# A change to a kernel

A Trainium2 kernel in Tile for eight cores. Each change is traced through the code before it is run; then its result is given, and at the end why.

## The inputs

From the reference program:

~~~python
kernel_name = 'mk_macaron_d1_jaxref_r4_a3cb0b'
~~~

The reference program's inputs, by name, type and shape, before any split over the cores:

~~~text
L0_attn_x: bfloat16 [2, 2048, 256]
L0_attn_Wq: bfloat16 [256, 256]
L0_attn_bq: bfloat16 [256]
L0_attn_Wk: bfloat16 [256, 1024]
L0_attn_bk: bfloat16 [1024]
L0_attn_Wv: bfloat16 [256, 1024]
L0_attn_bv: bfloat16 [1024]
L0_attn_Wo: bfloat16 [1024, 256]
L0_attn_bo: bfloat16 [256]
L0_attn_Wc: bfloat16 [16, 64]
L0_ffn_W_r: bfloat16 [256, 256]
L0_ffn_W_k: bfloat16 [256, 256]
L0_ffn_W_v: bfloat16 [256, 256]
L0_ffn_mu_r: bfloat16 [256]
L0_ffn_mu_k: bfloat16 [256]
~~~

## The kernel

This version passes the check below.

~~~python
import numpy as np
from concourse import bass, mybir
bf16 = mybir.dt.bfloat16
f32 = mybir.dt.float32
AF = mybir.ActivationFunctionType
OP = mybir.AluOpType
ALL = ("core_a", "core_b", "hbm")
G8 = [list(range(8))]
EPS = 1e-5
def input_shard_spec():
    return {
        "L0_attn_x": ("core_a", None, None),
        "L0_attn_Wq": (None, ALL),
        "L0_attn_bq": (ALL,),
        "L0_attn_Wk": (None, ALL),
        "L0_attn_bk": (ALL,),
        "L0_attn_Wv": (None, ALL),
    }
def _select_table():
    t = np.zeros((8, 32, 8), np.float32)
    for c in range(8):
        b, r = divmod(c, 4)
        for i in range(4):
            k = 4 * i + r - 1
            if k >= 0:
                t[c, k, i] = 1.0
                t[c, 8 * (k // 4) + 4 * b + k % 4, 4 + i] = 1.0
    return t
def kernel(tc, ins, outs):
    nc = tc.nc
    x = ins["L0_attn_x"]
    W = {k: ins["L0_ffn_W_" + k] for k in "rkv"}
    table = nc.inline_tensor(_select_table(), name="halo_select")
    from contextlib import ExitStack
    with ExitStack() as es:
        cst = es.enter_context(tc.sbuf_pool(name="cst", bufs=1))
        sm = es.enter_context(tc.sbuf_pool(name="sm", bufs=8))
        wk = es.enter_context(tc.sbuf_pool(name="wk", bufs=4))
        pp = es.enter_context(tc.sbuf_pool(name="pp", bufs=4))
        ps_s = es.enter_context(tc.psum_pool(name="ps_s", bufs=2))
        ps_a = es.enter_context(tc.psum_pool(name="ps_a", bufs=1))
        ps_o = es.enter_context(tc.psum_pool(name="ps_o", bufs=2))
        es.enter_context(tc.manual_schedule())
        def const(shape, dt, name):
            return cst.tile(shape, dt, name=name)
        wld = {k: const([128, 2, 256], bf16, "wld_" + k) for k in "rkv"}
        xb = const([128, 4, 256], bf16, "xb")
        xh = const([16, 256], bf16, "xh")
        sel32 = const([32, 8], f32, "sel32")
        mu = const([128, 2, 2], bf16, "mu")
        wq = const([128, 2, 32], bf16, "wq")
        wc = const([32, 128], bf16, "wc")
        bq = const([32, 1], bf16, "bq")
        bk = const([128, 1], bf16, "bk")
        wkk = const([128, 2, 128], bf16, "wkk")
        wv = const([128, 2, 128], bf16, "wv")
        wo = const([128, 8, 256], bf16, "wo")
        bv = const([128, 8], bf16, "bv")
        bo = const([128, 256], bf16, "bo")
        xa = [const([128, 8, 256], bf16, f"xa{i}") for i in range(4)]
        yr = [const([128, 8, 128], bf16, f"yr{i}") for i in range(4)]
        og = [const([128, 8, 256], bf16, f"og{i}") for i in range(4)]
        hal = const([32, 256], bf16, "hal")
        V = [[const([128, 4, 2, 65], bf16, f"v{b}{i}") for i in range(4)] for b in range(2)]
        ident = const([128, 128], bf16, "ident")
        mhalf = const([128, 4], f32, "mhalf")
        dummy = const([128, 1], f32, "dummy")
        nc.vector.memset(ident[:], 1.0)
        nc.vector.memset(mhalf[:], -0.5)
        pid = nc.sync.partition_id()
        rr = nc.sync.snap(pid % 4) if hasattr(nc.sync, "snap") else pid % 4
        xv = x[0].rearrange("(i q p) f -> q p i f", i=4, q=4, p=128)
        nc.sync.dma_start(out=xb[:, 0, :], in_=xv[bass.ds(rr, 1), :, 0, :].rearrange("o p f -> (o p) f"))
        nc.scalar.dma_start(out=xh[:], in_=x[0].rearrange("(k p) f -> k p f", p=128)[:, 127, :])
        nc.scalar.dma_start(out=wld["k"][:], in_=W["k"].rearrange("(a p) c -> p a c", p=128))
        nc.gpsimd.dma_start(out=mu[:, 0, :], in_=ins["L0_ffn_mu_r"].rearrange("(a p) -> p a", p=128))
        nc.gpsimd.dma_start(out=mu[:, 1, :], in_=ins["L0_ffn_mu_k"].rearrange("(a p) -> p a", p=128))
        nc.scalar.dma_start(out=wld["r"][:], in_=W["r"].rearrange("(a p) c -> p a c", p=128))
        nc.sync.dma_start(out=sel32[:], in_=table[bass.ds(pid, 1), :, :].rearrange("o p f -> (o p) f"))
        nc.sync.dma_start(out=xb[:, 1:4, :], in_=xv[bass.ds(rr, 1), :, 1:4, :].rearrange("o p i f -> (o p) i f"))
        nc.sync.dma_start(out=wld["v"][:], in_=W["v"].rearrange("(a p) c -> p a c", p=128))
        nc.gpsimd.affine_select(out=ident[:], in_=ident[:], pattern=[[-1, 128]], compare_op=OP.is_equal,
                                fill=0.0, base=0, channel_multiplier=1)
        nc.gpsimd.memset(wc[:], 0.0)
        nc.scalar.activation(dummy[:], mhalf[:, 0:1], AF.Exp)
        nc.sync.dma_start(out=wq[:], in_=ins["L0_attn_Wq"].rearrange("(a p) c -> p a c", p=128))
        nc.sync.dma_start(out=wc[0:16, 0:64], in_=ins["L0_attn_Wc"][:, :])
        nc.sync.dma_start(out=wc[16:32, 64:128], in_=ins["L0_attn_Wc"][:, :])
        nc.sync.dma_start(out=bq[:], in_=ins["L0_attn_bq"].rearrange("(p o) -> p o", o=1))
        nc.sync.dma_start(out=bk[:], in_=ins["L0_attn_bk"].rearrange("(p o) -> p o", o=1))
        nc.sync.dma_start(out=wkk[:], in_=ins["L0_attn_Wk"].rearrange("(a p) c -> p a c", p=128))
        nc.sync.dma_start(out=wv[:], in_=ins["L0_attn_Wv"].rearrange("(a p) c -> p a c", p=128))
        nc.sync.dma_start(out=wo[:], in_=ins["L0_attn_Wo"].rearrange("(a p) c -> p a c", p=128))
        nc.sync.dma_start(out=bv[:], in_=ins["L0_attn_bv"].rearrange("(a p) -> p a", p=128))
        nc.sync.dma_start(out=bo[:], in_=ins["L0_attn_bo"][:].partition_broadcast(128))
        cc = es.enter_context(tc.collective(
            replica_groups=G8, sems=16,
            shared_outs=[t[:] for t in xa + yr + og] + [hal[:]]))
        sems = list(cc.sems)
        def bcast(dst, src, **kw):
            s = sems.pop(0)
            inc = cc.remote_dma_broadcast_einops(dst, src, remote_sem=s, **kw)
            cc.wait_inc(s, inc, acquire=[dst])
        def ln_stats(src, n):
            st = sm.tile([n, 6], f32, name="st", tag="st")
            nc.vector.bn_stats(st[:], src)
            mv = sm.tile([n, 2], f32, name="mv", tag="mv")
            nc.vector.bn_aggr(mv[:], st[:])
            ve = sm.tile([n, 1], f32, name="ve", tag="ve")
            nc.vector.tensor_scalar(ve[:], mv[:, 1:2], EPS, None, op0=OP.add)
            rs = sm.tile([n, 1], f32, name="rs", tag="rs")
            nc.gpsimd.tensor_tensor(rs[:], ve[:], mhalf[:n, 0:1], op=OP.pow)
            return mv, rs
        def ln_apply(src, dst, st):
            nc.vector.tensor_scalar(dst, src, st[0][:, 0:1], st[1][:], op0=OP.subtract, op1=OP.mult)
        def transposed(src, dst):
            pt = ps_o.tile([128, 2, 128], bf16, tag="o", name="ptx")
            for ct in range(2):
                nc.tensor.transpose(pt[:, ct, :], src[:, ct * 128:(ct + 1) * 128], ident[:])
            nc.vector.tensor_copy(dst, pt[:])
        wT = {}
        def ffn(xt, resid, out, halo=None):
            pk = ps_o.tile([128, 2, 128], f32, tag="o", name="pk")
            for s in range(2):
                if s == 1 and halo is not None:
                    halo()
                    yield 0.1
                for jt in range(2):
                    for ct in range(2):
                        nc.tensor.matmul(pk[:, jt, :], lhsT=wT["k"][s][:, ct, jt * 128:(jt + 1) * 128],
                                         rhs=xt[:, ct, 1 - s:129 - s], start=(s == 0 and jt == 0 and ct == 0),
                                         stop=(s == 1 and ct == 1), skip_group_check=True)
            rk = wk.tile([128, 2, 128], bf16, name="rk", tag="rk")
            nc.vector.tensor_scalar(rk[:], pk[:], 0.0, None, op0=OP.max)
            pr = ps_o.tile([128, 256], f32, tag="o", name="pr")
            n = 0
            for s in range(2):
                for ct in range(2):
                    nc.tensor.matmul(pr[:], lhsT=xt[:, ct, 1 - s:129 - s], rhs=wT["r"][s][:, ct, :],
                                     start=(n == 0), stop=(n == 3))
                    n += 1
            k2 = wk.tile([128, 2, 128], bf16, name="k2", tag="k2")
            nc.vector.tensor_tensor(k2[:], rk[:], rk[:], op=OP.mult)
            yield 1.0
            th = wk.tile([128, 256], f32, name="th", tag="th")
            nc.scalar.activation(th[:], pr[:], AF.Tanh, scale=0.5)
            pv = ps_o.tile([128, 256], f32, tag="o", name="pv")
            for jt in range(2):
                nc.tensor.matmul(pv[:], lhsT=k2[:, jt, :], rhs=wT["v"][:, jt, :], start=(jt == 0), stop=(jt == 1))
            u = wk.tile([128, 256], f32, name="u", tag="u")
            nc.vector.scalar_tensor_tensor(u[:], th[:], 1.0, pv[:], op0=OP.add, op1=OP.mult)
            nc.vector.tensor_tensor(out, u[:], resid, op=OP.add)
            yield 0.3
        xnh = const([16, 256], bf16, "xnh")
        xt1 = [const([128, 2, 129], bf16, f"xt1_{i}") for i in range(4)]
        x1 = [const([128, 256], f32, f"x1_{i}") for i in range(4)]
        phs = const([128, 2, 4], bf16, "phs")
        def stage1(i):
            st = ln_stats(xb[:, i, :], 128)
            yield 0
            xn = wk.tile([128, 256], bf16, name="xn", tag="xn")
            ln_apply(xb[:, i, :], xn[:], st)
            transposed(xn, xt1[i][:, :, 1:129])
            nc.gpsimd.tensor_copy(xt1[i][:, :, 0:1], phs[:, :, i:i + 1])
            yield 0.2
            yield from ffn(xt1[i], xb[:, i, :], x1[i][:])
            st = ln_stats(x1[i][:], 128)
            yield 0
            xn2 = wk.tile([128, 256], bf16, name="xn2", tag="xn")
            ln_apply(x1[i][:], xn2[:], st)
            xs = wk.tile([128, 2, 128], bf16, name="xs", tag="xs")
            transposed(xn2, xs[:])
            bcast(xa[i][:], xs[:].rearrange("p a t -> p (a t)"), repeat="R p f -> S p R f")
            yield 0.2
        sel = const([32, 8], bf16, "sel")
        muf = const([128, 2, 2], f32, "muf")
        omu = const([128, 2, 2], f32, "omu")
        def prep_weight(k):
            pt = ps_o.tile([128, 2, 256], bf16, tag="o", name="pt")
            for ct in range(2):
                for dt_ in range(2):
                    nc.tensor.transpose(pt[:, ct, dt_ * 128:(dt_ + 1) * 128],
                                        wld[k][:, dt_, ct * 128:(ct + 1) * 128], ident[:])
            if k == "v":
                wT["v"] = const([128, 2, 256], bf16, "wvT")
                nc.scalar.mul(wT["v"][:], pt[:], 0.25)
            else:
                m = 0 if k == "r" else 1
                a = const([128, 2, 256], bf16, f"w{k}T1")
                b_ = const([128, 2, 256], bf16, f"w{k}T2")
                nc.vector.tensor_tensor(a[:], pt[:], muf[:, m, :].unsqueeze(2).to_broadcast([128, 2, 256]), op=OP.mult)
                for ct in range(2):
                    nc.scalar.activation(b_[:, ct, :], pt[:, ct, :], AF.Copy, scale=omu[:, m, ct:ct + 1])
                wT[k] = (a, b_)
        sth = ln_stats(xh[:], 16)
        s1 = [stage1(i) for i in range(4)]
        ln_apply(xh[:], xnh[:], sth)
        nc.vector.tensor_copy(muf[:], mu[:])
        nc.vector.tensor_scalar(omu[:], mu[:], -1.0, 1.0, op0=OP.mult, op1=OP.add)
        prep_weight("k")
        next(s1[0])
        nc.vector.tensor_copy(sel[:], sel32[:])
        ph = ps_o.tile([128, 2, 4], f32, tag="o", name="ph")
        for ct in range(2):
            nc.tensor.matmul(ph[:, ct, :], lhsT=xnh[:, ct * 128:(ct + 1) * 128], rhs=sel[0:16, 0:4],
                             start=True, stop=True)
        nc.vector.tensor_copy(phs[:], ph[:])
        next(s1[0])
        prep_weight("r")
        next(s1[1])
        next(s1[0])
        prep_weight("v")
        next(s1[1])
        next(s1[0])
        next(s1[2])
        next(s1[0])
        wqT = const([32, 2, 128], bf16, "wqT")
        wqc = const([128, 2, 128], bf16, "wqc")
        bqc = const([128, 1], f32, "bqc")
        bkf = const([128, 1], f32, "bkf")
        bvb = const([128, 8, 128], bf16, "bvb")
        bias_o = const([128, 256], f32, "bias_o")
        x1b = [const([128, 256], f32, f"x1b_{i}") for i in range(4)]
        def prep_q():
            nc.vector.tensor_copy(bkf[:], bk[:])
            pq = ps_o.tile([32, 2, 128], bf16, tag="o", name="pq")
            for ct in range(2):
                nc.tensor.transpose(pq[:, ct, :], wq[:, ct, :], ident[:])
            nc.scalar.copy(wqT[:], pq[:])
            pw = ps_o.tile([128, 2, 128], f32, tag="o", name="pw")
            for ct in range(2):
                nc.tensor.matmul(pw[:, ct, :], lhsT=wqT[:, ct, :], rhs=wc[:], start=True, stop=True)
            nc.scalar.copy(wqc[:], pw[:])
            pb = ps_o.tile([128, 1], f32, tag="o", name="pb")
            nc.tensor.matmul(pb[:], lhsT=wc[:], rhs=bq[:], start=True, stop=True)
            nc.scalar.copy(bqc[:], pb[:])
        def prep_bias():
            nc.gpsimd.tensor_copy(bvb[:], bv[:].unsqueeze(2).to_broadcast([128, 8, 128]))
            yield 0
            pbo = ps_o.tile([128, 256], f32, tag="o", name="pbo")
            for kt in range(8):
                nc.tensor.matmul(pbo[:], lhsT=bvb[:, kt, :], rhs=wo[:, kt, :], start=(kt == 0), stop=(kt == 7))
            nc.vector.tensor_tensor(bias_o[:], pbo[:], bo[:], op=OP.add)
            for i in range(4):
                nc.gpsimd.tensor_tensor(x1b[i][:], x1[i][:], bias_o[:], op=OP.add)
            yield 1.0
        for i in range(4):
            for b in range(2):
                nc.gpsimd.memset(V[b][i][:, :, :, 64:65], 1.0)
        qT = [[const([128, 512], bf16, f"qT{b}{i}") for i in range(4)] for b in range(2)]
        kT = [[const([128, 512], bf16, f"kT{b}{i}") for i in range(4)] for b in range(2)]
        Y = [const([128, 8, 128], bf16, f"Y{i}") for i in range(4)]
        rec = const([128, 2, 8, 4], f32, "rec")
        def project(b, i):
            xv_ = xa[i][:].rearrange("p r (a t) -> p a r t", a=2)
            for w_, bias_, dst in ((wqc, bqc, qT[b][i]), (wkk, bkf, kT[b][i])):
                p_ = ps_o.tile([128, 512], f32, tag="o", name="pqk")
                for ct in range(2):
                    nc.tensor.matmul(p_[:], lhsT=w_[:, ct, :], rhs=xv_[:, ct, 4 * b:4 * b + 4, :],
                                     start=(ct == 0), stop=(ct == 1))
                if i == 0 and w_ is wkk:
                    nc.scalar.activation(dst[:], p_[:], AF.Identity, bias=bias_[:])
                else:
                    nc.vector.tensor_scalar(dst[:], p_[:], bias_[:], None, op0=OP.add)
                if i > 0:
                    yield 0.53
            p_ = ps_o.tile([128, 4, 128], f32, tag="o", name="pvv")
            for q in range(4):
                for ct in range(2):
                    nc.tensor.matmul(p_[:, q, :], lhsT=xv_[:, ct, 4 * b + q, :], rhs=wv[:, ct, :],
                                     start=(ct == 0), stop=(ct == 1))
            nc.vector.tensor_copy(V[b][i][:, :, :, 0:64], p_[:].rearrange("p q (h l) -> p q h l", h=2))
            yield 0.53
        def finalize(i):
            pt = ps_o.tile([128, 8, 128], bf16, tag="o", name="pty")
            for kt in range(8):
                nc.tensor.transpose(pt[:, kt, :], yr[i][:, kt, :], ident[:])
            yT = wk.tile([128, 8, 128], bf16, name="yT", tag="yT")
            nc.vector.tensor_copy(yT[:], pt[:])
            yield 0.6
            po = ps_o.tile([128, 256], f32, tag="o", name="po")
            for kt in range(8):
                nc.tensor.matmul(po[:], lhsT=yT[:, kt, :], rhs=wo[:, kt, :], start=(kt == 0), stop=(kt == 7))
            x2 = wk.tile([128, 256], f32, name="x2", tag="x2")
            nc.vector.tensor_tensor(x2[:], po[:], x1b[i][:], op=OP.add)
            st = ln_stats(x2[:], 128)
            yield 1.05
            yield 0
            xn3 = wk.tile([128, 256], bf16, name="xn3", tag="xn3")
            ln_apply(x2[:], xn3[:], st)
            bcast(hal[8 * i:8 * i + 8, :], xn3[127:128, :], repeat="R p f -> S (R p) f")
            xt = wk.tile([128, 2, 129], bf16, name="xt3", tag="xt3")
            transposed(xn3, xt[:, :, 1:129])
            yield 0.2
            yield 0
            def halo():
                ph = ps_o.tile([128, 2, 1], f32, tag="o", name="ph3")
                n = 8 * (i + 1)
                for ct in range(2):
                    nc.tensor.matmul(ph[:, ct, :], lhsT=hal[0:n, ct * 128:(ct + 1) * 128],
                                     rhs=sel[0:n, 4 + i:5 + i], start=True, stop=True)
                nc.vector.tensor_copy(xt[:, :, 0:1], ph[:])
            ob = wk.tile([128, 256], bf16, name="ob", tag="ob")
            yield from ffn(xt, x2[:], ob[:], halo=halo)
            bcast(og[i][:], ob[:], repeat="R p f -> S p R f")
            for b in range(2):
                nc.sync.dma_start(out=outs[0][b, 512 * i:512 * i + 512, :].rearrange("(r p) f -> p r f", p=128),
                                  in_=og[i][:, 4 * b:4 * b + 4, :])
            yield 0
        steps = [(b, g, p) for g in range(8) for b in range(2) for p in range(g + 1)]
        S_t, P_t, acc_t = {}, {}, {}
        def qk(t):
            b, g, p = steps[t]
            S = S_t[t] = ps_s.tile([128, 2, 512], f32, tag="S", name="S")
            for kt in range(2):
                d = 128 if (p == g and kt == 1) else 0
                ki, kq = divmod(2 * p + kt, 4)
                for h in range(2):
                    hs = slice(64 * h, 64 * h + 64)
                    nc.tensor.matmul(S[:, h, 256 * kt:256 * kt + 256 - d],
                                     lhsT=kT[b][ki][hs, kq * 128:(kq + 1) * 128],
                                     rhs=qT[b][g // 2][hs, 256 * (g % 2) + d:256 * (g % 2) + 256],
                                     start=True, stop=True)
        def softexp(t):
            b, g, p = steps[t]
            S = S_t.pop(t)
            P = P_t[t] = pp.tile([128, 2, 512], bf16, tag="P", name="P")
            n = 384 if p == g else 512
            nc.scalar.activation(P[:, :, 0:n], S[:, :, 0:n], AF.Exp, scale=0.125)
            if p == g:
                for kt in range(2):
                    nc.gpsimd.affine_select(out=P[:, :, 256 * kt:256 * kt + 128], in_=P[:, :, 256 * kt:256 * kt + 128],
                                            pattern=[[0, 2], [1, 128]], compare_op=OP.is_ge, fill=0.0,
                                            base=0, channel_multiplier=-1)
        def av(t):
            b, g, p = steps[t]
            P = P_t.pop(t)
            if p == 0:
                acc_t[(b, g)] = [ps_a.tile([128, 2, 2, 65], f32, tag=f"acc{z}", name=f"acc{z}") for z in range(2)]
            acc = acc_t[(b, g)]
            for kt in range(2):
                ki, kq = divmod(2 * p + kt, 4)
                for h in range(2):
                    for qb in range(2):
                        if p == g and kt == 1 and qb == 0:
                            continue
                        col = 256 * kt + 128 * qb - (128 if p == g and kt == 1 else 0)
                        for z in range(2):
                            zs = slice(64 * z, 64 * z + 64)
                            nc.tensor.matmul(acc[z][:, h, qb, :], lhsT=P[zs, h, col:col + 128],
                                             rhs=V[b][ki][zs, kq, h, :],
                                             start=(p == 0 and kt == 0 and h == 0 and qb == 0),
                                             stop=(p == g and kt == qb), skip_group_check=True)
            if p == g:
                lo = wk.tile([128, 2, 2, 65], f32, name="lo", tag="lo")
                nc.vector.tensor_copy(lo[:], acc[0][:])
                u = wk.tile([128, 2, 2, 65], f32, name="su", tag="su")
                nc.vector.tensor_tensor(u[:], lo[:], acc[1][:], op=OP.add)
                rc = rec[:, b, g, :].rearrange("p (h q) -> p h q", h=2)
                nc.vector.reciprocal(rc, u[:, :, :, 64])
                i = g // 2
                s0 = 4 * b + 2 * (g % 2)
                nc.vector.tensor_tensor(
                    Y[i][:, s0:s0 + 2, :].rearrange("p q (h l) -> p h q l", h=2), u[:, :, :, 0:64],
                    rc.unsqueeze(3).to_broadcast([128, 2, 2, 64]), op=OP.mult)
                if g % 2 == 1 and b == 1:
                    bcast(yr[i][:], Y[i][:], rearrange="R p S f -> S p R f")
        def drain(g):
            for _ in g:
                pass
        next(s1[0])
        prep_q()
        next(s1[1])
        next(s1[2])
        proj = {(b, i): project(b, i) for i in range(4) for b in range(2)}
        drain(s1[0])
        for _ in range(2):
            next(s1[1])
        drain(proj[(0, 0)])
        qk(0)
        drain(proj[(1, 0)])
        tasks = []
        seq = [s1[1], proj[(0, 1)], proj[(1, 1)], prep_bias(), s1[2], s1[3]]
        release = {}
        credit = 0.0
        def hop(task):
            try:
                return next(task)
            except StopIteration:
                return None
        active = [s1[1], s1[2], s1[3]]
        waiting = [proj[(0, 1)], proj[(1, 1)], prep_bias(), proj[(0, 2)], proj[(1, 2)], proj[(0, 3)], proj[(1, 3)]]
        ready_at = {}
        rrp = 0
        for t in range(len(steps)):
            b, g, p = steps[t]
            if t + 1 < len(steps):
                b1, g1, p1 = steps[t + 1]
                if p1 == 0 and g1 % 2 == 0:
                    i1 = g1 // 2
                    drain(s1[i1])
                    drain(proj[(b1, i1)])
                qk(t + 1)
            softexp(t)
            if t >= 1:
                av(t - 1)
                bb, gg, p_ = steps[t - 1]
                if bb == 1 and gg % 2 == 1 and p_ == gg and gg < 7:
                    ready_at[t + 2] = finalize(gg // 2)
            if t in ready_at:
                active.insert(0, ready_at.pop(t))
            credit = min(credit + 0.4, 1.2)
            while len(active) < 2 and waiting:
                active.append(waiting.pop(0))
            k = 0
            while credit > 0 and active and k < 3:
                task = active[rrp % len(active)]
                c = hop(task)
                k += 1
                if c is None:
                    active.remove(task)
                    while len(active) < 2 and waiting:
                        active.append(waiting.pop(0))
                else:
                    credit -= c
                    rrp += 1
        av(len(steps) - 1)
        for task in active + waiting:
            drain(task)
        drain(finalize(3))
~~~

## The check

Each version is built for the chip and then run in the instruction-level simulator with its race detector on. The run must end, and the outputs must be finite and agree with the reference within bounds. A version can fail by a data race, a semaphore race, a deadlock, NaN or inf, wrong values, a read of memory that it has not written, or a refusal by the build. The simulator fills memory that was never written with NaN and refuses most reads of bytes that still belong to an earlier tile. Tile gives a tile its slot at its first write; tiles of one tag take their slots in the order in which the code first writes them, while other ready work may be reordered; a deadlock over slots is found when the kernel is built.

## Change 1, to the kernel above

~~~diff
--- before.py
+++ after.py
@@ -37,9 +37,9 @@
         sm = es.enter_context(tc.sbuf_pool(name="sm", bufs=8))
         wk = es.enter_context(tc.sbuf_pool(name="wk", bufs=4))
         pp = es.enter_context(tc.sbuf_pool(name="pp", bufs=4))
-        ps_s = es.enter_context(tc.psum_pool(name="ps_s", bufs=2))
-        ps_a = es.enter_context(tc.psum_pool(name="ps_a", bufs=1))
         ps_o = es.enter_context(tc.psum_pool(name="ps_o", bufs=2))
+        es_x = es.enter_context(ExitStack())
+        ps_x = es_x.enter_context(tc.psum_pool(name="ps_x", bufs=6))
         es.enter_context(tc.manual_schedule())
         def const(shape, dt, name):
             return cst.tile(shape, dt, name=name)
@@ -67,16 +67,16 @@
         dummy = const([128, 1], f32, "dummy")
         nc.vector.memset(ident[:], 1.0)
         nc.vector.memset(mhalf[:], -0.5)
+        nc.scalar.dma_start(out=mu[:, 1, :], in_=ins["L0_ffn_mu_k"].rearrange("(a p) -> p a", p=128))
+        nc.scalar.dma_start(out=wld["k"][:], in_=W["k"].rearrange("(a p) c -> p a c", p=128))
+        nc.scalar.dma_start(out=xh[:], in_=x[0].rearrange("(k p) f -> k p f", p=128)[:, 127, :])
         pid = nc.sync.partition_id()
         rr = nc.sync.snap(pid % 4) if hasattr(nc.sync, "snap") else pid % 4
         xv = x[0].rearrange("(i q p) f -> q p i f", i=4, q=4, p=128)
         nc.sync.dma_start(out=xb[:, 0, :], in_=xv[bass.ds(rr, 1), :, 0, :].rearrange("o p f -> (o p) f"))
-        nc.scalar.dma_start(out=xh[:], in_=x[0].rearrange("(k p) f -> k p f", p=128)[:, 127, :])
-        nc.scalar.dma_start(out=wld["k"][:], in_=W["k"].rearrange("(a p) c -> p a c", p=128))
-        nc.gpsimd.dma_start(out=mu[:, 0, :], in_=ins["L0_ffn_mu_r"].rearrange("(a p) -> p a", p=128))
-        nc.gpsimd.dma_start(out=mu[:, 1, :], in_=ins["L0_ffn_mu_k"].rearrange("(a p) -> p a", p=128))
+        nc.sync.dma_start(out=sel32[:], in_=table[bass.ds(pid, 1), :, :].rearrange("o p f -> (o p) f"))
+        nc.scalar.dma_start(out=mu[:, 0, :], in_=ins["L0_ffn_mu_r"].rearrange("(a p) -> p a", p=128))
         nc.scalar.dma_start(out=wld["r"][:], in_=W["r"].rearrange("(a p) c -> p a c", p=128))
-        nc.sync.dma_start(out=sel32[:], in_=table[bass.ds(pid, 1), :, :].rearrange("o p f -> (o p) f"))
         nc.sync.dma_start(out=xb[:, 1:4, :], in_=xv[bass.ds(rr, 1), :, 1:4, :].rearrange("o p i f -> (o p) i f"))
         nc.sync.dma_start(out=wld["v"][:], in_=W["v"].rearrange("(a p) c -> p a c", p=128))
         nc.gpsimd.affine_select(out=ident[:], in_=ident[:], pattern=[[-1, 128]], compare_op=OP.is_equal,
@@ -101,6 +101,16 @@
             s = sems.pop(0)
             inc = cc.remote_dma_broadcast_einops(dst, src, remote_sem=s, **kw)
             cc.wait_inc(s, inc, acquire=[dst])
+        early = [True]
+        def psum(shape, dt, name):
+            if early[0]:
+                return ps_x.tile(shape, dt, tag="x", name=name)
+            return ps_o.tile(shape, dt, tag="o", name=name)
+        def copy_out(dst, src):
+            if early[0]:
+                nc.scalar.copy(dst, src)
+            else:
+                nc.vector.tensor_copy(dst, src)
         def ln_stats(src, n):
             st = sm.tile([n, 6], f32, name="st", tag="st")
             nc.vector.bn_stats(st[:], src)
@@ -113,44 +123,50 @@
             return mv, rs
         def ln_apply(src, dst, st):
             nc.vector.tensor_scalar(dst, src, st[0][:, 0:1], st[1][:], op0=OP.subtract, op1=OP.mult)
-        def transposed(src, dst):
-            pt = ps_o.tile([128, 2, 128], bf16, tag="o", name="ptx")
+        def transposed(src):
+            pt = psum([128, 2, 128], bf16, "ptx")
             for ct in range(2):
                 nc.tensor.transpose(pt[:, ct, :], src[:, ct * 128:(ct + 1) * 128], ident[:])
-            nc.vector.tensor_copy(dst, pt[:])
+            return pt
         wT = {}
         def ffn(xt, resid, out, halo=None):
-            pk = ps_o.tile([128, 2, 128], f32, tag="o", name="pk")
+            pk = psum([128, 2, 128], f32, "pk")
             for s in range(2):
                 if s == 1 and halo is not None:
                     halo()
-                    yield 0.1
                 for jt in range(2):
                     for ct in range(2):
                         nc.tensor.matmul(pk[:, jt, :], lhsT=wT["k"][s][:, ct, jt * 128:(jt + 1) * 128],
                                          rhs=xt[:, ct, 1 - s:129 - s], start=(s == 0 and jt == 0 and ct == 0),
                                          stop=(s == 1 and ct == 1), skip_group_check=True)
             rk = wk.tile([128, 2, 128], bf16, name="rk", tag="rk")
-            nc.vector.tensor_scalar(rk[:], pk[:], 0.0, None, op0=OP.max)
-            pr = ps_o.tile([128, 256], f32, tag="o", name="pr")
+            if early[0]:
+                nc.scalar.activation(rk[:], pk[:], AF.Relu)
+            else:
+                nc.vector.tensor_scalar(rk[:], pk[:], 0.0, None, op0=OP.max)
+            pr = psum([128, 256], f32, "pr")
             n = 0
             for s in range(2):
                 for ct in range(2):
                     nc.tensor.matmul(pr[:], lhsT=xt[:, ct, 1 - s:129 - s], rhs=wT["r"][s][:, ct, :],
                                      start=(n == 0), stop=(n == 3))
                     n += 1
+            if early[0]:
+                yield 0.8
             k2 = wk.tile([128, 2, 128], bf16, name="k2", tag="k2")
             nc.vector.tensor_tensor(k2[:], rk[:], rk[:], op=OP.mult)
-            yield 1.0
             th = wk.tile([128, 256], f32, name="th", tag="th")
             nc.scalar.activation(th[:], pr[:], AF.Tanh, scale=0.5)
-            pv = ps_o.tile([128, 256], f32, tag="o", name="pv")
+            if not early[0]:
+                yield 0.8
+            pv = psum([128, 256], f32, "pv")
             for jt in range(2):
                 nc.tensor.matmul(pv[:], lhsT=k2[:, jt, :], rhs=wT["v"][:, jt, :], start=(jt == 0), stop=(jt == 1))
+            if early[0]:
+                yield 0.3
             u = wk.tile([128, 256], f32, name="u", tag="u")
             nc.vector.scalar_tensor_tensor(u[:], th[:], 1.0, pv[:], op0=OP.add, op1=OP.mult)
             nc.vector.tensor_tensor(out, u[:], resid, op=OP.add)
-            yield 0.3
         xnh = const([16, 256], bf16, "xnh")
         xt1 = [const([128, 2, 129], bf16, f"xt1_{i}") for i in range(4)]
         x1 = [const([128, 256], f32, f"x1_{i}") for i in range(4)]
@@ -160,60 +176,68 @@
             yield 0
             xn = wk.tile([128, 256], bf16, name="xn", tag="xn")
             ln_apply(xb[:, i, :], xn[:], st)
-            transposed(xn, xt1[i][:, :, 1:129])
+            pt = transposed(xn)
+            if early[0]:
+                yield 0.1
+            copy_out(xt1[i][:, :, 1:129], pt[:])
             nc.gpsimd.tensor_copy(xt1[i][:, :, 0:1], phs[:, :, i:i + 1])
-            yield 0.2
+            yield 0
             yield from ffn(xt1[i], xb[:, i, :], x1[i][:])
             st = ln_stats(x1[i][:], 128)
             yield 0
             xn2 = wk.tile([128, 256], bf16, name="xn2", tag="xn")
             ln_apply(x1[i][:], xn2[:], st)
+            pt = transposed(xn2)
+            if early[0]:
+                yield 0.1
             xs = wk.tile([128, 2, 128], bf16, name="xs", tag="xs")
-            transposed(xn2, xs[:])
+            copy_out(xs[:], pt[:])
+            yield 0
             bcast(xa[i][:], xs[:].rearrange("p a t -> p (a t)"), repeat="R p f -> S p R f")
-            yield 0.2
         sel = const([32, 8], bf16, "sel")
         muf = const([128, 2, 2], f32, "muf")
         omu = const([128, 2, 2], f32, "omu")
-        def prep_weight(k):
-            pt = ps_o.tile([128, 2, 256], bf16, tag="o", name="pt")
+        wT["v"] = const([128, 2, 256], bf16, "wvT")
+        for k in "kr":
+            wT[k] = (const([128, 2, 256], bf16, f"w{k}T1"), const([128, 2, 256], bf16, f"w{k}T2"))
+        def weight_t(k):
+            pt = ps_x.tile([128, 2, 256], bf16, tag="x", name="pt")
             for ct in range(2):
                 for dt_ in range(2):
                     nc.tensor.transpose(pt[:, ct, dt_ * 128:(dt_ + 1) * 128],
                                         wld[k][:, dt_, ct * 128:(ct + 1) * 128], ident[:])
-            if k == "v":
-                wT["v"] = const([128, 2, 256], bf16, "wvT")
-                nc.scalar.mul(wT["v"][:], pt[:], 0.25)
-            else:
-                m = 0 if k == "r" else 1
-                a = const([128, 2, 256], bf16, f"w{k}T1")
-                b_ = const([128, 2, 256], bf16, f"w{k}T2")
-                nc.vector.tensor_tensor(a[:], pt[:], muf[:, m, :].unsqueeze(2).to_broadcast([128, 2, 256]), op=OP.mult)
-                for ct in range(2):
-                    nc.scalar.activation(b_[:, ct, :], pt[:, ct, :], AF.Copy, scale=omu[:, m, ct:ct + 1])
-                wT[k] = (a, b_)
+            return pt
         sth = ln_stats(xh[:], 16)
+        nc.vector.tensor_copy(muf[:, 1, :], mu[:, 1, :])
+        nc.vector.tensor_scalar(omu[:, 1, :], mu[:, 1, :], -1.0, 1.0, op0=OP.mult, op1=OP.add)
+        ptk = weight_t("k")
+        for s, m_ in ((0, muf), (1, omu)):
+            for ct in range(2):
+                nc.scalar.activation(wT["k"][s][:, ct, :], ptk[:, ct, :], AF.Copy, scale=m_[:, 1, ct:ct + 1])
         s1 = [stage1(i) for i in range(4)]
         ln_apply(xh[:], xnh[:], sth)
-        nc.vector.tensor_copy(muf[:], mu[:])
-        nc.vector.tensor_scalar(omu[:], mu[:], -1.0, 1.0, op0=OP.mult, op1=OP.add)
-        prep_weight("k")
         next(s1[0])
         nc.vector.tensor_copy(sel[:], sel32[:])
-        ph = ps_o.tile([128, 2, 4], f32, tag="o", name="ph")
+        nc.vector.tensor_copy(muf[:, 0, :], mu[:, 0, :])
+        nc.vector.tensor_scalar(omu[:, 0, :], mu[:, 0, :], -1.0, 1.0, op0=OP.mult, op1=OP.add)
+        ptr = weight_t("r")
+        for ct in range(2):
+            nc.scalar.activation(wT["r"][1][:, ct, :], ptr[:, ct, :], AF.Copy, scale=omu[:, 0, ct:ct + 1])
+        ph = ps_x.tile([128, 2, 4], f32, tag="x", name="ph")
         for ct in range(2):
             nc.tensor.matmul(ph[:, ct, :], lhsT=xnh[:, ct * 128:(ct + 1) * 128], rhs=sel[0:16, 0:4],
                              start=True, stop=True)
+        next(s1[0])
         nc.vector.tensor_copy(phs[:], ph[:])
         next(s1[0])
-        prep_weight("r")
+        next(s1[1])
+        nc.vector.tensor_tensor(wT["r"][0][:], ptr[:], muf[:, 0, :].unsqueeze(2).to_broadcast([128, 2, 256]), op=OP.mult)
+        next(s1[0])
+        ptv = weight_t("v")
+        nc.scalar.mul(wT["v"][:], ptv[:], 0.25)
         next(s1[1])
         next(s1[0])
-        prep_weight("v")
         next(s1[1])
-        next(s1[0])
-        next(s1[2])
-        next(s1[0])
         wqT = const([32, 2, 128], bf16, "wqT")
         wqc = const([128, 2, 128], bf16, "wqc")
         bqc = const([128, 1], f32, "bqc")
@@ -222,31 +246,31 @@
         bias_o = const([128, 256], f32, "bias_o")
         x1b = [const([128, 256], f32, f"x1b_{i}") for i in range(4)]
         def prep_q():
-            nc.vector.tensor_copy(bkf[:], bk[:])
-            pq = ps_o.tile([32, 2, 128], bf16, tag="o", name="pq")
+            pq = psum([32, 2, 128], bf16, "pq")
             for ct in range(2):
                 nc.tensor.transpose(pq[:, ct, :], wq[:, ct, :], ident[:])
             nc.scalar.copy(wqT[:], pq[:])
-            pw = ps_o.tile([128, 2, 128], f32, tag="o", name="pw")
+            yield
+            pw = psum([128, 2, 128], f32, "pw")
             for ct in range(2):
                 nc.tensor.matmul(pw[:, ct, :], lhsT=wqT[:, ct, :], rhs=wc[:], start=True, stop=True)
             nc.scalar.copy(wqc[:], pw[:])
-            pb = ps_o.tile([128, 1], f32, tag="o", name="pb")
+            pb = psum([128, 1], f32, "pb")
             nc.tensor.matmul(pb[:], lhsT=wc[:], rhs=bq[:], start=True, stop=True)
             nc.scalar.copy(bqc[:], pb[:])
+            nc.scalar.copy(bkf[:], bk[:])
         def prep_bias():
             nc.gpsimd.tensor_copy(bvb[:], bv[:].unsqueeze(2).to_broadcast([128, 8, 128]))
             yield 0
-            pbo = ps_o.tile([128, 256], f32, tag="o", name="pbo")
+            yield 0
+            pbo = psum([128, 256], f32, "pbo")
             for kt in range(8):
                 nc.tensor.matmul(pbo[:], lhsT=bvb[:, kt, :], rhs=wo[:, kt, :], start=(kt == 0), stop=(kt == 7))
             nc.vector.tensor_tensor(bias_o[:], pbo[:], bo[:], op=OP.add)
+            yield 1.0
             for i in range(4):
                 nc.gpsimd.tensor_tensor(x1b[i][:], x1[i][:], bias_o[:], op=OP.add)
-            yield 1.0
-        for i in range(4):
-            for b in range(2):
-                nc.gpsimd.memset(V[b][i][:, :, :, 64:65], 1.0)
+                yield 0
         qT = [[const([128, 512], bf16, f"qT{b}{i}") for i in range(4)] for b in range(2)]
         kT = [[const([128, 512], bf16, f"kT{b}{i}") for i in range(4)] for b in range(2)]
         Y = [const([128, 8, 128], bf16, f"Y{i}") for i in range(4)]
@@ -254,17 +278,16 @@
         def project(b, i):
             xv_ = xa[i][:].rearrange("p r (a t) -> p a r t", a=2)
             for w_, bias_, dst in ((wqc, bqc, qT[b][i]), (wkk, bkf, kT[b][i])):
-                p_ = ps_o.tile([128, 512], f32, tag="o", name="pqk")
+                p_ = psum([128, 512], f32, "pqk")
                 for ct in range(2):
                     nc.tensor.matmul(p_[:], lhsT=w_[:, ct, :], rhs=xv_[:, ct, 4 * b:4 * b + 4, :],
                                      start=(ct == 0), stop=(ct == 1))
-                if i == 0 and w_ is wkk:
+                if early[0] and w_ is wkk:
                     nc.scalar.activation(dst[:], p_[:], AF.Identity, bias=bias_[:])
                 else:
                     nc.vector.tensor_scalar(dst[:], p_[:], bias_[:], None, op0=OP.add)
-                if i > 0:
-                    yield 0.53
-            p_ = ps_o.tile([128, 4, 128], f32, tag="o", name="pvv")
+                yield 0.53
+            p_ = psum([128, 4, 128], f32, "pvv")
             for q in range(4):
                 for ct in range(2):
                     nc.tensor.matmul(p_[:, q, :], lhsT=xv_[:, ct, 4 * b + q, :], rhs=wv[:, ct, :],
@@ -272,13 +295,14 @@
             nc.vector.tensor_copy(V[b][i][:, :, :, 0:64], p_[:].rearrange("p q (h l) -> p q h l", h=2))
             yield 0.53
         def finalize(i):
-            pt = ps_o.tile([128, 8, 128], bf16, tag="o", name="pty")
+            tail = i == 3
+            pt = psum([128, 8, 128], bf16, "pty")
             for kt in range(8):
                 nc.tensor.transpose(pt[:, kt, :], yr[i][:, kt, :], ident[:])
             yT = wk.tile([128, 8, 128], bf16, name="yT", tag="yT")
             nc.vector.tensor_copy(yT[:], pt[:])
-            yield 0.6
-            po = ps_o.tile([128, 256], f32, tag="o", name="po")
+            yield 0.55
+            po = psum([128, 256], f32, "po")
             for kt in range(8):
                 nc.tensor.matmul(po[:], lhsT=yT[:, kt, :], rhs=wo[:, kt, :], start=(kt == 0), stop=(kt == 7))
             x2 = wk.tile([128, 256], f32, name="x2", tag="x2")
@@ -288,25 +312,30 @@
             yield 0
             xn3 = wk.tile([128, 256], bf16, name="xn3", tag="xn3")
             ln_apply(x2[:], xn3[:], st)
+            pt = transposed(xn3)
+            xt = wk.tile([128, 2, 129], bf16, name="xt3", tag="xt3")
+            copy_out(xt[:, :, 1:129], pt[:])
+            yield 0.1
             bcast(hal[8 * i:8 * i + 8, :], xn3[127:128, :], repeat="R p f -> S (R p) f")
-            xt = wk.tile([128, 2, 129], bf16, name="xt3", tag="xt3")
-            transposed(xn3, xt[:, :, 1:129])
-            yield 0.2
+            yield 0
             yield 0
             def halo():
-                ph = ps_o.tile([128, 2, 1], f32, tag="o", name="ph3")
+                ph = psum([128, 2, 1], f32, "ph3")
                 n = 8 * (i + 1)
                 for ct in range(2):
                     nc.tensor.matmul(ph[:, ct, :], lhsT=hal[0:n, ct * 128:(ct + 1) * 128],
                                      rhs=sel[0:n, 4 + i:5 + i], start=True, stop=True)
                 nc.vector.tensor_copy(xt[:, :, 0:1], ph[:])
             ob = wk.tile([128, 256], bf16, name="ob", tag="ob")
-            yield from ffn(xt, x2[:], ob[:], halo=halo)
+            if not tail:
+                halo()
+                yield 0.05
+            yield from ffn(xt, x2[:], ob[:], halo=halo if tail else None)
+            yield 0
             bcast(og[i][:], ob[:], repeat="R p f -> S p R f")
             for b in range(2):
                 nc.sync.dma_start(out=outs[0][b, 512 * i:512 * i + 512, :].rearrange("(r p) f -> p r f", p=128),
                                   in_=og[i][:, 4 * b:4 * b + 4, :])
-            yield 0
         steps = [(b, g, p) for g in range(8) for b in range(2) for p in range(g + 1)]
         S_t, P_t, acc_t = {}, {}, {}
         def qk(t):
@@ -363,68 +392,99 @@
                 nc.vector.tensor_tensor(
                     Y[i][:, s0:s0 + 2, :].rearrange("p q (h l) -> p h q l", h=2), u[:, :, :, 0:64],
                     rc.unsqueeze(3).to_broadcast([128, 2, 2, 64]), op=OP.mult)
-                if g % 2 == 1 and b == 1:
-                    bcast(yr[i][:], Y[i][:], rearrange="R p S f -> S p R f")
-        def drain(g):
-            for _ in g:
+        def hop(task):
+            for c in task:
+                return c
+            return None
+        def drain(task):
+            for _ in task:
                 pass
-        next(s1[0])
-        prep_q()
-        next(s1[1])
-        next(s1[2])
+        pq_ = prep_q()
+        hop(s1[0])
+        hop(s1[1])
+        hop(s1[2])
+        hop(s1[1])
+        hop(s1[0])
+        hop(s1[2])
+        hop(s1[0])
+        hop(s1[1])
+        hop(s1[2])
+        hop(s1[0])
+        hop(pq_)
+        hop(s1[3])
+        hop(s1[2])
+        drain(pq_)
+        hop(s1[1])
+        hop(s1[3])
+        hop(s1[2])
+        hop(s1[1])
+        for b in range(2):
+            for i in range(4):
+                nc.gpsimd.memset(V[b][i][:, :, :, 64:65], 1.0)
+        hop(s1[3])
         proj = {(b, i): project(b, i) for i in range(4) for b in range(2)}
-        drain(s1[0])
-        for _ in range(2):
-            next(s1[1])
-        drain(proj[(0, 0)])
+        hop(proj[(0, 0)])
+        hop(s1[1])
+        hop(proj[(0, 0)])
+        hop(proj[(0, 0)])
+        hop(s1[2])
+        early[0] = False
+        es_x.close()
+        ps_s = es.enter_context(tc.psum_pool(name="ps_s", bufs=2))
+        ps_a = es.enter_context(tc.psum_pool(name="ps_a", bufs=1))
         qk(0)
-        drain(proj[(1, 0)])
-        tasks = []
-        seq = [s1[1], proj[(0, 1)], proj[(1, 1)], prep_bias(), s1[2], s1[3]]
-        release = {}
+        active = [proj[(1, 0)], s1[2]]
+        waiting = [s1[3], proj[(0, 1)], proj[(1, 1)], prep_bias(), proj[(0, 2)], proj[(1, 2)], proj[(0, 3)], proj[(1, 3)]]
+        start_at = {}
+        sends = {}
         credit = 0.0
-        def hop(task):
-            try:
-                return next(task)
-            except StopIteration:
-                return None
-        active = [s1[1], s1[2], s1[3]]
-        waiting = [proj[(0, 1)], proj[(1, 1)], prep_bias(), proj[(0, 2)], proj[(1, 2)], proj[(0, 3)], proj[(1, 3)]]
-        ready_at = {}
-        rrp = 0
+        turn = 0
+        def run_background(credit):
+            nonlocal turn
+            done = set()
+            while credit > 0:
+                while len(active) < 2 and waiting:
+                    active.append(waiting.pop(0))
+                cand = [a_ for a_ in active if id(a_) not in done]
+                if not cand:
+                    break
+                task = cand[turn % len(cand)]
+                c = hop(task)
+                if c is None:
+                    active.remove(task)
+                else:
+                    done.add(id(task))
+                    credit -= c
+                    turn += 1
+            return credit
         for t in range(len(steps)):
             b, g, p = steps[t]
             if t + 1 < len(steps):
                 b1, g1, p1 = steps[t + 1]
                 if p1 == 0 and g1 % 2 == 0:
-                    i1 = g1 // 2
-                    drain(s1[i1])
-                    drain(proj[(b1, i1)])
+                    drain(s1[g1 // 2])
+                    drain(proj[(b1, g1 // 2)])
                 qk(t + 1)
             softexp(t)
+            for i in sends.pop(t, ()):
+                bcast(yr[i][:], Y[i][:], rearrange="R p S f -> S p R f")
+            if t in start_at:
+                active.insert(0, start_at.pop(t))
+            credit = min(credit + (0.4 if p < g else 0.3), 1.0)
+            late = t >= 1 and steps[t - 1][2] == 0
+            if late:
+                credit = run_background(credit)
             if t >= 1:
                 av(t - 1)
                 bb, gg, p_ = steps[t - 1]
                 if bb == 1 and gg % 2 == 1 and p_ == gg and gg < 7:
-                    ready_at[t + 2] = finalize(gg // 2)
-            if t in ready_at:
-                active.insert(0, ready_at.pop(t))
-            credit = min(credit + 0.4, 1.2)
-            while len(active) < 2 and waiting:
-                active.append(waiting.pop(0))
-            k = 0
-            while credit > 0 and active and k < 3:
-                task = active[rrp % len(active)]
-                c = hop(task)
-                k += 1
-                if c is None:
-                    active.remove(task)
-                    while len(active) < 2 and waiting:
-                        active.append(waiting.pop(0))
-                else:
-                    credit -= c
-                    rrp += 1
+                    sends[t + 2] = [gg // 2]
+                    start_at[t + 4] = finalize(gg // 2)
+            if not late:
+                credit = run_background(credit)
         av(len(steps) - 1)
         for task in active + waiting:
             drain(task)
+        bcast(yr[3][:], Y[3][:], rearrange="R p S f -> S p R f")
+        early_tail = True
         drain(finalize(3))
~~~

### Trace

1. The diff, in order:
   - Pools: ps_s and ps_a are no longer opened at the start. ps_x (6 bufs, tag "x") opens after ps_o.
   - Loads: mu, wld["k"], xh and sel32 are reordered, and mu moves from the gpsimd queue to scalar.
   - Helpers: `psum` and `copy_out` switch on `early[0]`.
   - ffn, stage1: new yields, Relu on ScalarE while early, and `transposed` returns its PSUM tile.
   - Weights: prep_weight is split into weight_t plus inline scaling.
   - prep_q gains a yield. prep_bias gets a second `yield 0` and now yields 1.0 before the x1b writes.
   - V memsets move later. project yields for every i.
   - finalize: halo and broadcast order change.
   - The yr broadcast leaves `av` for `sends[t + 2]`, and finalize starts at t + 4.
   - Prologue hops are rewritten. ps_x closes and ps_s and ps_a open. The background loop becomes run_background.

2. PSUM space. Early: ps_o 2 banks + ps_x 6 = 8. After the close: ps_o 2, ps_s two tiles of 4 KiB = 4, ps_a two tags = 2, again 8. The Trainium skill gives 8 banks of 2 KiB per partition. The largest tag "x" tile, [128,512] f32, is exactly one bank. Space closes.

3. Could a generator hold a ps_x tile across `es_x.close()`? Early stage1 yields: y1 stats, y2 transpose, y3 copy, y4 pr, y5 pv, y6 second stats, y7 second transpose, y8 copy, then the broadcast. Hops before the close: s1[0] and s1[1] reach their end; s1[2] gets six and stands at y6, with pv already consumed; s1[3] gets three and stands at y3, with its transpose copied. proj(0,0) has made all three writes, each followed by its read. No tile is left open.

4. Can six slots of tag "x" deadlock? Write order: ptk, ptr, ph, ptx0, pk0, pr0, ptv, ptx1, pv0, pk1, pr1, pv1; by ptx1, ptr's vector read into wT["r"][0] is already issued, and pr0 is read by Tanh before pv0. Later: pv2 takes pk2's slot after its Relu; proj(0,0)'s tiles take those of pr2, pw and pb, all read by then. Every reuse follows the last read in program order, so no cycle forms.

5. Weights and operands. wT["k"][0] gets muf[:,1] and [1] gets omu[:,1]; r uses index 0, the same mapping as before. wT["r"][0] is written before s1[0]'s fourth hop enters ffn; wT["v"] before the fifth issues pv. phs is copied before s1[0]'s third hop reads it. The Trainium skill lets ScalarE read PSUM in any dtype and lists relu in every table set. These operands are legal.

6. Are projections in time? Before qk(1), `drain(proj[(b1, g1 // 2)])` finishes proj(1,0). Before step 6 proj(0,1) is drained, before step 9 proj(1,1). The drains cover s1 and proj, but none covers prep_bias before finalize.

7. Does prep_bias write x1b[0] before finalize(0) reads it in its second segment, `nc.vector.tensor_tensor(x2[:], po[:], x1b[i][:], op=OP.add)`? The trips, with A the active list:
   - t=0: proj(1,0) is already drained, credit 0.3. It is removed, A=[s12,s13]. s12 yields 0, s13 yields 0.8; credit −0.5, turn 2.
   - t=1: −0.2, nothing.
   - t=2: 0.2. s12 ends, p01 joins; s13 yields 0 (x1[3] now written), p01 0.53; −0.33, turn 4.
   - t=3: −0.03.
   - t=4: 0.37. s13 0, p01 0.53; −0.16, turn 6.
   - t=5: p01 drained; 0.14. s13 ends, p01 is removed, A=[p11,bias]; p11 0.53; −0.39, turn 7.
   - t=6: av(5) completes g=1, b=1, so `sends[8]` and `start_at[10]` are set. Credit 0.01. bias takes its first yield 0, p11 0.53; −0.52, turn 9.
   - t=7: −0.12.
   - t=8: p11 drained, yr[0] sent. 0.18. bias takes its second yield 0, p11 is removed, p02 joins and costs 0.53; −0.35, turn 11.

8. Continuing:
   - t=9: 0.05. A=[bias,p02], 11%2=1, p02; −0.48, turn 12.
   - t=10: finalize(0) is inserted, A=[fin0,bias,p02]; −0.08.
   - t=11: 0.22. 12%3=0, fin0 runs its first segment (pty, yT), 0.55; −0.33, turn 13.
   - t=12: 0.07. 13%3=1, bias writes pbo and bias_o, then stops at `yield 1.0`; −0.93, turn 14. No x1b is written.
   - t=13: −0.53. t=14: −0.13.
   - t=15, p==g: 0.17. 14%3=2, p02; −0.36, turn 15.
   - t=16: 0.04. 15%3=0, fin0 runs its second segment: the po matmuls, then the add reading x1b[0].

   At t=16 prep_bias is still parked before `nc.gpsimd.tensor_tensor(x1b[i][:], x1[i][:], bias_o[:], op=OP.add)`. No other line writes x1b. In the old code those four writes preceded `yield 1.0`, inside the same hop as bias_o.

9. Could rounding change this? The tightest values are 0.01 at t=6 and 0.04 at t=16, far above float error. The order is fixed in Python and identical on all cores. Tile builds dependencies from the order in which accesses are traced, so a read traced before the only write gets no edge from that write; the later write would merely wait for the read.

10. Remaining places. Broadcasts: four each of xa, yr, hal and og consume exactly 16 semaphores. yr[0] is sent at t=8, before fin0's first read at t=11; the last yr is sent before finalize(3). `nonlocal turn` binds to the kernel's local, and `hop` leaves its generators open. These close.

11. Forecast: the certain fault is finalize(0) reading x1b[0] at t=16 with no earlier write. The tile has not even received its slot by then, so the never-written read should be met before any output could show NaN. A bare NaN report, or a refusal worded as a build error, is the less likely form.

Verdict before the run: it reads memory that it has not written, or goes out of bounds (chance of passing: 4 in 100).

### Result

The version read memory that it had not written, or went out of bounds.

~~~text
concourse.bass_interp.WorkerFailure: Worker process crashed during simulation: 1 (exit code 1), 2 (exit code 1), 3 (exit code 1), 4 (exit code 1), 5 (exit code 1), 6 (exit code 1), 8 (exit code 1)
Worker 1 raised RuntimeError: Attempt to read data for sbuf tensor x1b_0_301 (id: 87) accessed memory that's uninitialized
(The other workers' errors are in this exception's `raised`, and on stderr.)
~~~

## Trying a fix

Steps 7 and 8 found it: `x1b_0_301` is x1b[0], read by finalize(0) at t=16 while prep_bias waits at `yield 1.0`. The repair must issue the write of x1b[i] before that add. Draining it inside finalize guarantees this for every i and keeps the spread writes.

~~~diff
--- before.py
+++ after.py
@@ -303,4 +303,5 @@
             nc.vector.tensor_copy(yT[:], pt[:])
             yield 0.55
+            drain(bias_task)
             po = psum([128, 256], f32, "po")
             for kt in range(8):
@@ -435,5 +436,6 @@
         qk(0)
         active = [proj[(1, 0)], s1[2]]
-        waiting = [s1[3], proj[(0, 1)], proj[(1, 1)], prep_bias(), proj[(0, 2)], proj[(1, 2)], proj[(0, 3)], proj[(1, 3)]]
+        bias_task = prep_bias()
+        waiting = [s1[3], proj[(0, 1)], proj[(1, 1)], bias_task, proj[(0, 2)], proj[(1, 2)], proj[(0, 3)], proj[(1, 3)]]
         start_at = {}
         sends = {}
~~~

At t=16 the drain issues all four x1b writes before the add; every x1 is written by t=2. pbo was already consumed at t=12, so no tag "o" tile is added. The exhausted generator merely leaves active at its next hop. The first hal rows are then sent at t=22, before finalize(1) starts at t=24. The main risk is a later race or order fault hidden by this early stop. Chance of passing: 88 in 100.

The patched version passed the check.

The pass confirms that finishing prep_bias inside finalize removes the uninitialized read; the patched version was not run on a chip. The patch cures the fault. It does not keep the spread writes, as was said before the run: it gives up the spacing of the four x1b writes, which now follow one another at t=16. The code leaves another order to the rotation: finalize(1)'s halo reads hal rows that finalize(0) sends, and no drain forces that.

## Why change 1 failed

The deciding rule is Tile's: dependencies follow the order in which the code emits accesses, so a write emitted after a read cannot supply it. The generators' hops set that order. Before the change, the x1b writes shared one hop with the bias_o add and came ahead of `yield 1.0`.

A chip would be harmed (not run): finalize(0) would add whatever bytes the slot held.

The trace in hindsight. Steps 7 and 8 decided it, and the cause is the real one. Recounted, the turns and credits from t=0 to t=16 agree, as do the hop counts (nine each for s1[0] and s1[1], six for s1[2], three for s1[3]), the write order in step 4 and the 16 semaphores in step 10.

Step 9 is false in a detail: "The tightest values are 0.01 at t=6 and 0.04 at t=16". The trace's own list has −0.03 at t=3, which is nearer zero than 0.04. The conclusion that rounding cannot flip the order stands.

The result settles the open form of the failure in step 11: an uninitialized read. No step rested on left-out lines.

To carry over. When a yield is added, or moved in front of writes, in a cooperatively scheduled generator, or when the costs or start points of its rotation change, run the credit rotation up to the first reader in another generator, and check whether any drain forces the writer to finish before that reader is emitted.
